# A change to a kernel

A Trainium2 kernel in Tile. Each change is traced through the code before it is run; then its result is given, and at the end why.

## The inputs

The reference program's inputs, by name, type and shape:

~~~text
L0_attn_x: float32 [8, 512, 128]
L0_attn_W_in: float32 [4, 128, 776]
L0_attn_conv_w: float32 [4, 512, 4]
L0_attn_conv_b: float32 [4, 512]
L0_attn_dt_bias: float32 [4, 8]
L0_attn_A_log: float32 [4, 8]
L0_attn_D: float32 [4, 8]
L0_attn_gate_norm_w: float32 [4, 256]
L0_attn_W_out: float32 [4, 256, 128]
L0_attn_block_norm_w: float32 [4, 128]
L0_attn_final_norm_w: float32 [128]
L0_ffn_norm_weight: float32 [128]
L0_ffn_router_w: float32 [8, 128]
L0_ffn_sw1: float32 [128, 512]
L0_ffn_sb1: float32 [512]
L0_ffn_sw2: float32 [512, 128]
L0_ffn_sb2: float32 [128]
L0_ffn_ew1: float32 [8, 128, 512]
L0_ffn_eb1: float32 [8, 512]
L0_ffn_ew2: float32 [8, 512, 128]
L0_ffn_eb2: float32 [8, 128]
L0_c: float32 [8, 128]
L0_wmod: float32 [128, 768]
~~~

## The kernel

This version passes the check below.

~~~python
from contextlib import ExitStack
import concourse.bass as bass
import concourse.tile as tile
from concourse import mybir
from concourse._compat import with_exitstack
from concourse.masks import make_identity
F32 = mybir.dt.float32
AF = mybir.ActivationFunctionType
ALU = mybir.AluOpType
AX = mybir.AxisListType
PSUM = bass.MemoryType.PSUM
P = 128
Q = 128
HD = 32
GROUP = 2
TT = 256
LEAD = 4
@with_exitstack
def adaln_mamba_moe(
    ctx: ExitStack,
    tc: tile.TileContext,
    x: bass.AP,
    W_in: bass.AP,
    conv_w: bass.AP,
    conv_b: bass.AP,
    dt_bias: bass.AP,
    A_log: bass.AP,
    D: bass.AP,
    gate_w: bass.AP,
    W_out: bass.AP,
    block_w: bass.AP,
    final_w: bass.AP,
    ffn_w: bass.AP,
    router_w: bass.AP,
    sw1: bass.AP,
    sb1: bass.AP,
    sw2: bass.AP,
    sb2: bass.AP,
    ew1: bass.AP,
    eb1: bass.AP,
    ew2: bass.AP,
    eb2: bass.AP,
    c: bass.AP,
    wmod: bass.AP,
    out: bass.AP,
):
    nc = tc.nc
    B, L, DM = x.shape
    NL, _, NPROJ = W_in.shape
    DI = W_out.shape[1]
    NH = D.shape[1]
    E, _, FH = ew1.shape
    NC = L // Q
    NB = DI // P
    NX = NB + 2
    KT = conv_w.shape[2]
    HB = P // HD
    FK = FH // P
    DT0 = NPROJ - NH
    E1 = E + 1
    T = B * L
    ER = T
    NT = (2 * T + E * (TT - 1)) // TT
    RW = DM + 2
    const = ctx.enter_context(tc.tile_pool(name="const", bufs=1))
    stay = ctx.enter_context(tc.tile_pool(name="stay", bufs=B // 2))
    small = ctx.enter_context(tc.tile_pool(name="small", bufs=4))
    norm = ctx.enter_context(tc.tile_pool(name="norm", bufs=4))
    cT = const.tile([P, B], F32, name="cT")
    wm = const.tile([P, 6 * DM], F32, name="wm")
    bw = const.tile([P, NL], F32, name="bw")
    gw = const.tile([P, NL, NB], F32, name="gw")
    cw = const.tile([P, NL, NX, KT], F32, name="cw")
    cbias = const.tile([P, NL, NX], F32, name="cbias")
    dtb = const.tile([P, NL, NH], F32, name="dtb")
    negA = const.tile([P, NL, NH], F32, name="negA")
    Dch = const.tile([P, NL, NB], F32, name="Dch")
    fw = const.tile([P, DM], F32, name="fw")
    nw = const.tile([P, 1], F32, name="nw")
    hs = {}
    with nc.allow_non_contiguous_dma(reason="small parameters, laid out once"):
        nc.scalar.dma_start(cT, c.rearrange("b d -> d b"))
        nc.scalar.dma_start(wm, wmod)
        nc.gpsimd.dma_start(bw, block_w.rearrange("l p -> p l"))
        nc.gpsimd.dma_start(cw, conv_w.rearrange("l (k p) t -> p l k t", p=P))
        nc.gpsimd.dma_start(cbias, conv_b.rearrange("l (k p) -> p l k", p=P))
    ident = const.tile([P, P], F32, name="ident")
    make_identity(nc, ident)
    ones = const.tile([P, P], F32, name="ones")
    nc.gpsimd.memset(ones, 1.0)
    upto = const.tile([P, P], F32, name="upto")
    nc.gpsimd.affine_select(
        out=upto, in_=ones, pattern=[[1, P]], compare_op=ALU.is_ge, fill=0.0, base=0, channel_multiplier=-1
    )
    unread = const.tile([P, DM], F32, name="unread")
    mhalf = const.tile([P, NC], F32, name="mhalf")
    nc.gpsimd.memset(mhalf, -0.5)
    sc = const.tile([P, B], F32, name="sc")
    nc.scalar.activation(sc, cT, AF.Silu)
    scb = const.tile([P, B, P], F32, name="scb")
    nc.vector.tensor_copy(scb, sc.unsqueeze(2).to_broadcast([P, B, P]))
    with nc.allow_non_contiguous_dma(reason="small parameters, laid out once"):
        nc.gpsimd.dma_start(
            dtb.rearrange("p l h -> p (l h)"),
            dt_bias.rearrange("l h -> (l h)").partition_broadcast(P),
        )
        nc.gpsimd.dma_start(
            negA.rearrange("p l h -> p (l h)"),
            A_log.rearrange("l h -> (l h)").partition_broadcast(P),
        )
        for q in range(HB):
            nc.gpsimd.dma_start(
                Dch[q * HD : (q + 1) * HD],
                D.rearrange("l (k q) -> q l k", q=HB)[q].partition_broadcast(HD),
            )
        nc.gpsimd.dma_start(gw, gate_w.rearrange("l (k p) -> p l k", p=P))
        nc.gpsimd.dma_start(fw, final_w.partition_broadcast(P))
        nc.gpsimd.dma_start(nw, ffn_w.unsqueeze(1))
    def step(gen):
        return gen is not None and next(gen, gen) is not gen
    def finish(gen):
        while step(gen):
            pass
    def rsqrt(dst, src, scale, eps):
        nc.gpsimd.tensor_scalar(dst, src, scale, eps, ALU.mult, ALU.add)
        nc.gpsimd.tensor_tensor(dst, dst, mhalf[:, : dst.shape[1]], ALU.pow)
    def squares(ht, ss):
        for s in range(NC):
            nc.scalar.activation(unread, ht[:, s, :], AF.Square, accum_out=ss[:, s : s + 1])
    def layernorm_mod(xt, scale, shift, ht, name):
        st = small.tile([P, NC, 6], F32, tag="st", name=f"st{name}")
        mv = small.tile([P, NC, 2], F32, tag="mv", name=f"mv{name}")
        rs = small.tile([P, NC], F32, tag="rs", name=f"rs{name}")
        for s in range(NC):
            nc.vector.bn_stats(st[:, s, :], xt[:, s, :])
        for s in range(NC):
            nc.vector.bn_aggr(mv[:, s, :], st[:, s, :])
        yield
        rsqrt(rs, mv[:, :, 1], 1.0, 1e-5)
        yield
        for s in range(NC):
            nc.vector.tensor_scalar(
                ht[:, s, :], xt[:, s, :], mv[:, s, 0:1], rs[:, s : s + 1], ALU.subtract, ALU.mult
            )
        nc.vector.tensor_mul(ht, ht, scale.unsqueeze(1).to_broadcast([P, NC, DM]))
        nc.vector.tensor_add(ht, ht, shift.unsqueeze(1).to_broadcast([P, NC, DM]))
        yield
    def rms_transposed(b, eps, wcol, name, bank, pool, rest=1):
        ht = hs[b]
        ss = small.tile([P, NC], F32, tag="ss", name=f"ss{name}")
        squares(ht, ss)
        yield
        rs = small.tile([P, NC], F32, tag="rs", name=f"rr{name}")
        rsqrt(rs, ss, 1.0 / DM, eps)
        yield
        hn = norm.tile([P, NC, DM], F32, tag="hn", name=f"hn{name}")
        for s in range(NC):
            nc.scalar.activation(hn[:, s, :], ht[:, s, :], AF.Copy, scale=rs[:, s : s + 1])
        for _ in range(rest):
            yield
        pt = bank(f"pt{name}")
        for s in range(NC):
            nc.tensor.transpose(pt[:, s * P : (s + 1) * P], hn[:, s, :], ident)
        hT = pool.tile([P, L], F32, tag="hT", name=f"hT{name}")
        nc.scalar.activation(hT, pt[:, :L], AF.Copy, scale=wcol)
        hTs[b] = hT
    hTs, hp, xp, xs = {}, {}, {}, {}
    G2 = 2 * NC
    fp = ctx.enter_context(tc.tile_pool(name="fp", bufs=1))
    fx = ctx.enter_context(tc.tile_pool(name="fx", bufs=B // 2))
    frow = ctx.enter_context(tc.tile_pool(name="frow", bufs=2))
    f2 = ctx.enter_context(tc.tile_pool(name="f2", bufs=2))
    lists = ctx.enter_context(tc.tile_pool(name="lists", bufs=1, space=bass.MemoryType.DRAM))
    rwT = fp.tile([P, E], F32, name="rwT")
    b1 = fp.tile([P, E1, FK], F32, name="b1")
    b2 = fp.tile([E1, DM], F32, name="b2")
    rank = fp.tile([P, E], F32, name="rank")
    below = fp.tile([P, P], F32, name="below")
    base = fp.tile([P, E], F32, name="base")
    tok = fp.tile([P, G2], F32, name="tok")
    blank = fp.tile([P, 2, RW], F32, name="blank")
    taken = [fp.tile([P, E], F32, name="taken0")]
    xg = lists.tile([E * ER + TT, RW], F32, name="xg")
    yg = lists.tile([2 * T + NT * TT, DM], F32, name="yg")
    mods = lists.tile([B, 4, DM], F32, name="mods")
    def prepare_experts():
        with nc.allow_non_contiguous_dma(reason="small parameters, laid out once"):
            nc.sync.dma_start(rwT, router_w.rearrange("e d -> d e"))
            nc.sync.dma_start(b1[:, :E, :], eb1.rearrange("e (k p) -> p e k", p=P))
            nc.sync.dma_start(b1[:, E, :], sb1.rearrange("(k p) -> p k", p=P))
        nc.sync.dma_start(b2[:E, :], eb2)
        nc.sync.dma_start(b2[E:, :], sb2.unsqueeze(0))
        nc.gpsimd.memset(blank, 0.0)
        exact = dict(allow_small_or_imprecise_dtypes=True)
        nc.gpsimd.iota(blank[:, :, DM + 1], pattern=[[1, 2]], base=2 * T, channel_multiplier=2, **exact)
        yield
        nc.gpsimd.iota(rank, pattern=[[-1, E]], base=E, channel_multiplier=0, **exact)
        nc.gpsimd.iota(base, pattern=[[ER, E]], base=0, channel_multiplier=0, **exact)
        yield
        nc.gpsimd.memset(taken[0], 0.0)
        nc.gpsimd.tensor_sub(below, upto, ident)
        nc.gpsimd.iota(tok, pattern=[[L, 2], [1, NC]], base=0, channel_multiplier=NC, **exact)
        yield
        pm = pbank("pmods")
        nc.tensor.matmul(pm[:B, : 4 * DM], sc, wm[:, 2 * DM :], start=True, stop=True)
        pv = pm[:B, : 4 * DM].rearrange("p (k d) -> p k d", d=DM)
        mod = norm.tile([P, NC, DM], F32, tag="hn", name="mod")
        mag = norm.tile([P, NC, DM], F32, tag="hn", name="mag")
        yield
        nc.scalar.activation(mag[:B, :2, :], pv[:, 0:4:3, :], AF.Abs)
        nc.scalar.copy(mod[:B, 1, :], pv[:, 1, :])
        nc.scalar.activation(mod[:B, 2, :], pv[:, 2, :], AF.Copy, bias=1.0)
        yield
        nc.vector.tensor_scalar(mag[:B, 2:, :], pv[:, 0:4:3, :], 0.0, 2.0, ALU.is_ge, ALU.mult)
        nc.vector.tensor_scalar_max(mag[:B, :2, :], mag[:B, :2, :], 0.25)
        for k in range(2):
            nc.vector.scalar_tensor_tensor(
                mod[:B, 3 * k, :], mag[:B, 2 + k, :], -1.0, mag[:B, k, :], ALU.add, ALU.mult
            )
        nc.vector.tensor_mul(mod[:B, 0, :], mod[:B, 0, :], fw[:B])
        yield
        nc.sync.dma_start(mods, mod[:B])
        n = 2 * TT
        for r in range(0, E * ER + TT, n):
            yield
            n = min(n, E * ER + TT - r)
            nc.sync.dma_start(
                xg[r : r + n, :].rearrange("(n p s) w -> p n (s w)", p=P, s=2),
                blank.rearrange("p s w -> p (s w)").unsqueeze(1).to_broadcast([P, n // TT, 2 * RW]),
            )
        yield
    hTx, cms, scatters, rowpools = {}, {}, [], [frow]
    def power(v, name):
        y = small.tile([P, G2], F32, tag="py", name=f"py{name}")
        t = small.tile([P, G2], F32, tag="pt", name=f"pt{name}")
        nc.scalar.activation(y, v, AF.Ln)
        nc.scalar.activation(y, y, AF.Exp, scale=-0.5)
        yield
        nc.vector.tensor_mul(t, y, y)
        nc.vector.tensor_mul(t, t, v)
        nc.vector.tensor_scalar(t, t, -0.5, 1.5, ALU.mult, ALU.add)
        nc.vector.tensor_mul(y, y, t)
        return y
    def mean_squares(h, eps, name):
        ss = small.tile([P, G2], F32, tag="pss", name=f"pss{name}")
        for j in range(G2):
            nc.scalar.activation(unread, h[:, j, :], AF.Square, accum_out=ss[:, j : j + 1])
            if j == NC - 1:
                yield
        yield
        v = small.tile([P, G2], F32, tag="pv", name=f"pv{name}")
        nc.vector.tensor_scalar(v, ss, 1.0 / DM, eps, ALU.mult, ALU.add)
        return (yield from power(v, name))
    def rejoin(g):
        md = []
        for b in (2 * g, 2 * g + 1):
            md.append(norm.tile([P, NC, DM], F32, tag="hn", name=f"md{b}"))
            nc.sync.dma_start(
                md[-1].rearrange("p k d -> p (k d)"), mods[b].rearrange("k d -> (k d)").partition_broadcast(P)
            )
        def both(k):
            for i in range(2):
                yield slice(i * NC, (i + 1) * NC), md[i][:, k, :].unsqueeze(1).to_broadcast([P, NC, DM])
        h, xt = hp[g].rearrange("p b s d -> p (b s) d"), xp[g].rearrange("p b s d -> p (b s) d")
        rs = yield from mean_squares(h, 1e-5, f"F{g}")
        for j in range(G2):
            nc.vector.scalar_tensor_tensor(
                h[:, j, :], h[:, j, :], rs[:, j : j + 1], md[j // NC][:, 0, :], ALU.mult, ALU.mult
            )
        yield
        nc.vector.tensor_add(xt, xt, h)
        st = small.tile([P, NC, 6], F32, tag="st", name=f"stF{g}")
        mv = small.tile([P, G2, 2], F32, tag="pmv", name=f"mvF{g}")
        for i in range(2):
            for s in range(NC):
                nc.vector.bn_stats(st[:, s, :], xt[:, i * NC + s, :])
            for s in range(NC):
                nc.vector.bn_aggr(mv[:, i * NC + s, :], st[:, s, :])
            if i == 0:
                yield
                st = small.tile([P, NC, 6], F32, tag="st", name=f"stG{g}")
        v = small.tile([P, G2], F32, tag="pv", name=f"pvL{g}")
        nc.vector.tensor_scalar_add(v, mv[:, :, 1], 1e-5)
        rs = yield from power(v, f"L{g}")
        off = small.tile([P, G2], F32, tag="poff", name=f"off{g}")
        nc.vector.scalar_tensor_tensor(off, mv[:, :, 0], -1.0, rs, ALU.mult, ALU.mult)
        yield
        for j in range(G2):
            nc.scalar.activation(
                h[:, j, :], xt[:, j, :], AF.Identity, bias=off[:, j : j + 1], scale=rs[:, j : j + 1]
            )
            if j == NC - 1:
                yield
        yield
        for t, m in both(2):
            nc.vector.tensor_mul(h[:, t, :], h[:, t, :], m)
        yield
        for t, m in both(1):
            nc.vector.tensor_add(h[:, t, :], h[:, t, :], m)
        yield
        rs = yield from mean_squares(h, 1e-8, f"G{g}")
        yield
        while scatters and scatters[0][0] <= g - 2:
            scatter(*scatters.pop(0)[1:])
        rows = [rowpools[-1].tile([P, G2, RW], F32, tag=f"row{c}", name=f"row{c}_{g}") for c in range(2)]
        for j in range(G2):
            nc.scalar.activation(rows[0][:, j, :DM], h[:, j, :], AF.Copy, scale=rs[:, j : j + 1])
            if j == NC - 1:
                yield
        yield
        for c in range(2):
            nc.scalar.activation(rows[c][:, :, DM + 1], tok, AF.Copy, bias=float(c * T + 2 * g * L))
        pr = None
        for i in range(2):
            pt = pbank(f"ptF{g}_{i}")
            t = slice(i * NC, (i + 1) * NC)
            for s in range(NC):
                nc.tensor.transpose(pt[:, s * P : (s + 1) * P], rows[0][:, i * NC + s, :DM], ident)
            nc.vector.tensor_copy(rows[1][:, t, :DM], rows[0][:, t, :DM])
            yield
            hT = h[:, t, :].rearrange("p s d -> p (s d)")
            nc.scalar.activation(hT, pt[:, :L], AF.Copy, scale=nw)
            hTx[2 * g + i] = hT
        yield
        pr = pbank(f"pr{g}")
        for j in range(G2):
            nc.tensor.matmul(
                pr[:, j * E : (j + 1) * E],
                hTx[2 * g + j // NC][:, j % NC * P : (j % NC + 1) * P],
                rwT,
                start=True,
                stop=True,
            )
        yield
        def t3(tag):
            return f2.tile([P, G2, E], F32, tag=tag, name=f"{tag}{g}")
        def t2(tag):
            return f2.tile([P, G2], F32, tag=tag, name=f"{tag}{g}")
        def wide(col):
            return col.unsqueeze(2).to_broadcast([P, G2, E])
        p = t3("prob")
        nc.scalar.activation(p.rearrange("p s e -> p (s e)"), pr[:, : G2 * E], AF.Exp, scale=-1.0)
        yield
        rk = rank.unsqueeze(1).to_broadcast([P, G2, E])
        nc.vector.tensor_scalar_add(p, p, 1.0)
        nc.vector.reciprocal(p, p)
        def first_largest(src, n):
            m, r, oh = t2(f"m{n}"), t2(f"r{n}"), t3(f"oh{n}")
            nc.vector.tensor_reduce(m, src, AX.X, ALU.max)
            nc.vector.tensor_tensor(oh, src, wide(m), ALU.is_equal)
            nc.vector.tensor_mul(oh, oh, rk)
            nc.vector.tensor_reduce(r, oh, AX.X, ALU.max)
            nc.vector.tensor_tensor(oh, oh, wide(r), ALU.is_equal)
            return m, oh
        m1, oh1 = first_largest(p, 1)
        rest = t3("rest")
        nc.vector.scalar_tensor_tensor(rest, oh1, -2.0, p, ALU.mult, ALU.add)
        yield
        m2, oh2 = first_largest(rest, 2)
        mx, before = t3("mx"), t3("before")
        nc.vector.tensor_add(mx, oh1, oh2)
        nc.vector.tensor_copy(before[:, 0, :], taken[g])
        for j in range(1, G2):
            nc.vector.tensor_add(before[:, j, :], before[:, j - 1, :], mx[:, j - 1, :])
        taken.append(fp.tile([P, E], F32, name=f"taken{g + 1}"))
        nc.vector.tensor_add(taken[g + 1], before[:, G2 - 1, :], mx[:, G2 - 1, :])
        pp = pbank(f"pos{g}")
        n = G2 * E
        nc.tensor.matmul(pp[:, :n], below, mx.rearrange("p s e -> p (s e)"), start=True, stop=False)
        nc.tensor.matmul(pp[:, :n], ones, before.rearrange("p s e -> p (s e)"), start=False, stop=True)
        yield
        den = t2("den")
        nc.vector.scalar_tensor_tensor(den, m1, 1e-6, m2, ALU.add, ALU.add)
        nc.vector.reciprocal(den, den)
        for c, m in enumerate((m1, m2)):
            nc.vector.tensor_mul(rows[c][:, :, DM], m, den)
        pos = rest
        nc.vector.tensor_add(
            pos, pp[:, :n].rearrange("p (s e) -> p s e", e=E), base.unsqueeze(1).to_broadcast([P, G2, E])
        )
        for c, oh in enumerate((oh1, oh2)):
            nc.vector.tensor_mul(oh, oh, pos)
            ix = rowpools[-1].tile([P, G2], mybir.dt.uint32, tag=f"ix{c}", name=f"ix{c}_{g}")
            at = t2(f"at{c}")
            nc.vector.tensor_reduce(at, oh, AX.X, ALU.add)
            nc.vector.tensor_copy(ix, at)
            for j in range(G2):
                scatters.append((g, xg, rows[c][:, j, :], ix[:, j : j + 1], "rows"))
        yield
        cm = fx.tile([P, G2, E1], F32, tag="cm", name=f"cm{g}")
        nc.vector.memset(cm[:, :, E:], 1.0)
        nc.vector.tensor_mul(p, mx, p)
        nc.vector.tensor_mul(cm[:, :, :E], p, wide(den))
        for i in range(2):
            cms[2 * g + i] = cm[:, i * NC : (i + 1) * NC, :]
        yield
    def scatter(to, of, ix, group):
        i = nc.gpsimd.indirect_dma_start(
            out=to, out_offset=bass.IndirectOffsetOnAxis(ap=ix, axis=0), in_=of, in_offset=None
        )
        tc.declare_no_dep(i.ins, group=group, reason="the rows that they write are distinct")
        tc.add_to_no_dep_group(group, i.ins)
    front = ctx.enter_context(ExitStack())
    xbp = front.enter_context(tc.tile_pool(name="xbp", bufs=5, side="right"))
    psP = front.enter_context(tc.tile_pool(name="psP", bufs=3, space=PSUM))
    def pbank(name):
        return psP.tile([P, 512], F32, tag="p", name=name)
    with ExitStack() as actx:
        wp = actx.enter_context(tc.tile_pool(name="wp", bufs=2))
        htp = actx.enter_context(tc.tile_pool(name="htp", bufs=4))
        szp = actx.enter_context(tc.tile_pool(name="szp", bufs=4))
        grp = actx.enter_context(tc.tile_pool(name="grp", bufs=3))
        one = actx.enter_context(tc.tile_pool(name="one", bufs=1))
        wk = actx.enter_context(tc.tile_pool(name="wk", bufs=2))
        w3 = actx.enter_context(tc.tile_pool(name="w3", bufs=3))
        df = actx.enter_context(tc.tile_pool(name="df", bufs=6))
        rows = actx.enter_context(tc.tile_pool(name="rows", bufs=3, space=bass.MemoryType.DRAM))
        psX = actx.enter_context(tc.tile_pool(name="psX", bufs=1, space=PSUM))
        psG = actx.enter_context(tc.tile_pool(name="psG", bufs=1, space=PSUM))
        psY = actx.enter_context(tc.tile_pool(name="psY", bufs=2, space=PSUM))
        psO = actx.enter_context(tc.tile_pool(name="psO", bufs=1, space=PSUM))
        U = NL * B
        NI = U * NC
        n = NC * NH
        Wi, Wo, dg = {}, {}, {}
        hT, sz, xbc, px, pz = {}, {}, {}, {}, {}
        vs, us, rr, ww, dts, aa, pcs, cums, edec, dtd, crow, ecum = ({} for _ in range(12))
        dV, Ms, xTs, xds, xes, pg, py, st, gs, sqs, po = ({} for _ in range(11))
        def load_weights(l):
            Wi[l] = wp.tile([P, NPROJ], F32, tag="Wi", name=f"Wi{l}")
            nc.sync.dma_start(Wi[l], W_in[l])
            Wo[l] = wp.tile([P, NB, DM], F32, tag="Wo", name=f"Wo{l}")
            nc.sync.dma_start(Wo[l], W_out[l].rearrange("(k p) m -> p k m", p=P))
        def scale_weights(l):
            dg[l] = wp.tile([P, NB, P], F32, tag="dg", name=f"dg{l}")
            for k in range(NB):
                nc.gpsimd.tensor_scalar_mul(Wo[l][:, k, :], Wo[l][:, k, :], gw[:, l, k : k + 1])
                nc.gpsimd.tensor_scalar_mul(dg[l][:, k, :], ident, Dch[:, l, k : k + 1])
        def enter(b):
            if b % 2 == 0:
                xp[b // 2] = fx.tile([P, 2, NC, DM], F32, tag="x", name=f"x{b}")
                hp[b // 2] = stay.tile([P, 2, NC, DM], F32, tag="h", name=f"h{b}")
            xs[b] = xt = xp[b // 2][:, b % 2]
            nc.sync.dma_start(xt, x[b].rearrange("(s p) d -> p s d", p=P))
            yield
            pm = pbank(f"pmA{b}")
            nc.tensor.matmul(pm[:, : 2 * DM], scb[:, b, :], wm[:, : 2 * DM], start=True, stop=True)
            md = norm.tile([P, 2, DM], F32, tag="md", name=f"mdA{b}")
            nc.scalar.copy(md[:, 0, :], pm[:, :DM])
            nc.scalar.activation(md[:, 1, :], pm[:, DM : 2 * DM], AF.Copy, bias=1.0)
            hs[b] = ht = hp[b // 2][:, b % 2]
            yield from layernorm_mod(xt, md[:, 1, :], md[:, 0, :], ht, f"A{b}")
            yield from rms_transposed(b, 1e-5, bw[:, 0:1], f"A{b}", pbank, htp)
            hT[b] = hTs.pop(b)
        def renorm(u):
            l, b = divmod(u, B)
            yield from rms_transposed(b, 1e-5, bw[:, l + 1 : l + 2], f"_{u}", pbank, htp, NC - 2)
            hT[u + B] = hTs.pop(b)
        def project_x(v, k):
            l = v // B
            px[v, k] = pbank(f"px{v}_{k}")
            c0 = DI + k * P
            nc.tensor.matmul(px[v, k][:, :L], Wi[l][:, c0 : c0 + P], hT[v], start=True, stop=True)
        def project_z(v):
            l = v // B
            for k in range(NB):
                pz[v, k] = pbank(f"pz{v}_{k}")
                nc.tensor.matmul(pz[v, k][:, :L], Wi[l][:, k * P : (k + 1) * P], hT[v], start=True, stop=True)
        def conv_first(v, k):
            l = v // B
            if k == 0:
                xbc[v] = xbp.tile([P, NX, L], F32, tag="xbc", name=f"xbc{v}")
            nc.scalar.activation(
                xbc[v][:, k, :],
                px[v, k][:, :L],
                AF.Identity,
                bias=cbias[:, l, k : k + 1],
                scale=cw[:, l, k, KT - 1 : KT],
            )
        def conv_tap(v, k, d):
            l = v // B
            nc.vector.scalar_tensor_tensor(
                xbc[v][:, k, d:],
                px[v, k][:, : L - d],
                cw[:, l, k, KT - 1 - d : KT - d],
                xbc[v][:, k, d:],
                ALU.mult,
                ALU.add,
            )
        def silu(v):
            sz[v] = szp.tile([P, NB, L], F32, tag="sz", name=f"sz{v}")
            for k in range(NB):
                nc.scalar.activation(sz[v][:, k, :], pz.pop((v, k))[:, :L], AF.Silu)
            nc.scalar.activation(xbc[v], xbc[v], AF.Silu)
        def project_dt(v):
            l = v // B
            g, bi = divmod(v, GROUP)
            pp = pbank(f"pdt{v}")
            for s in range(NC):
                nc.tensor.matmul(
                    pp[:, s * NH : (s + 1) * NH], hT[v][:, s * P : (s + 1) * P], Wi[l][:, DT0:], start=True, stop=True
                )
            if bi == 0:
                vs[g] = grp.tile([P, GROUP, n], F32, tag="v", name=f"v{g}")
            nc.vector.tensor_add(
                vs[g][:, bi, :].rearrange("p (s h) -> p s h", h=NH),
                pp[:, :n].rearrange("p (s h) -> p s h", h=NH),
                dtb[:, l, :].unsqueeze(1).to_broadcast([P, NC, NH]),
            )
        def softplus_a(g):
            us[g] = u = one.tile([P, GROUP * n], F32, tag="u", name=f"u{g}")
            nc.scalar.activation(u, vs[g].rearrange("p g n -> p (g n)"), AF.Abs)
            nc.scalar.activation(u, u, AF.Exp, scale=-1.0)
        def softplus_b(g):
            m = GROUP * n
            u = us[g]
            q = pbank(f"spb{g}").rearrange("p (k m) -> p k m", m=m)
            rec = wk.tile([P, m], F32, tag="rec", name=f"rec{g}")
            rr[g] = r = one.tile([P, m], F32, tag="r", name=f"r{g}")
            ww[g] = w = one.tile([P, m], F32, tag="w", name=f"w{g}")
            nc.vector.tensor_scalar_add(q[:, 0, :], u, 2.0)
            nc.vector.reciprocal(rec, q[:, 0, :])
            nc.vector.tensor_scalar_mul(q[:, 1, :], u, 2.0)
            nc.vector.tensor_mul(r, q[:, 1, :], rec)
            nc.vector.tensor_mul(q[:, 2, :], q[:, 1, :], rec)
            nc.vector.scalar_tensor_tensor(w, q[:, 2, :], 0.25, r, ALU.mult, ALU.mult)
        def softplus_c(g):
            m = GROUP * n
            w = ww[g]
            u = pbank(f"spc{g}")[:, :m]
            nc.vector.tensor_scalar(u, w, 1.0 / 15, 1.0 / 13, ALU.mult, ALU.add)
            nc.vector.tensor_mul(u, u, w)
            for k in range(5, 2, -1):
                to = us[g] if k == 3 else u
                nc.vector.scalar_tensor_tensor(to, u, 1.0 / (2 * k + 1), w, ALU.add, ALU.mult)
        def softplus_d(g):
            l = g * GROUP // B
            m = GROUP * n
            r, w, v = rr.pop(g), ww.pop(g), vs.pop(g).rearrange("p g n -> p (g n)")
            u = pbank(f"spd{g}")[:, :m]
            nc.vector.tensor_scalar_add(u, us.pop(g), 1.0 / 5)
            nc.vector.tensor_mul(u, u, w)
            nc.vector.scalar_tensor_tensor(u, u, 1.0 / 3, w, ALU.add, ALU.mult)
            nc.vector.scalar_tensor_tensor(u, u, 1.0, r, ALU.add, ALU.mult)
            nc.vector.scalar_tensor_tensor(u, v, 0.0, u, ALU.max, ALU.add)
            aa[g] = grp.tile([P, m], F32, tag="a", name=f"a{g}")
            nc.vector.tensor_mul(
                aa[g].rearrange("p (s h) -> p s h", h=NH),
                u.rearrange("p (s h) -> p s h", h=NH),
                negA[:, l, :].unsqueeze(1).to_broadcast([P, GROUP * NC, NH]),
            )
            dts[g] = grp.tile([P, m], F32, tag="dt", name=f"dt{g}")
            nc.vector.tensor_copy(dts[g], u)
        def sums_a(g):
            m = GROUP * n
            a = aa.pop(g)
            pcs[g] = pc = pbank(f"pc{g}")
            nc.tensor.matmul(pc[:, :m], upto, a, start=True, stop=True)
            nc.tensor.matmul(pc[:, m : 2 * m], ones, a, start=True, stop=True)
            nc.tensor.matmul(pc[:m, 2 * m : 2 * m + Q], a, upto, start=True, stop=True)
        def sums_b(g):
            m = GROUP * n
            pc = pcs.pop(g)
            cums[g] = grp.tile([P, m], F32, tag="cum", name=f"cum{g}")
            nc.vector.tensor_copy(cums[g], pc[:, :m])
            edec[g] = ed = grp.tile([P, 2, m], F32, tag="edec", name=f"edec{g}")
            nc.vector.tensor_tensor(ed[:, 0, :], pc[:, m : 2 * m], cums[g], ALU.subtract)
            ct = wk.tile([P, 2, Q], F32, tag="ct", name=f"ct{g}")
            nc.scalar.copy(ct[:m, 0, :], pc[:m, 2 * m : 2 * m + Q])
            nc.scalar.activation(ct[:m, 1, :], pc[:m, 2 * m : 2 * m + Q], AF.Exp)
            nc.scalar.activation(ed[:, 1, :], pc[:, m : 2 * m], AF.Exp)
            nc.scalar.activation(ed[:, 0, :], ed[:, 0, :], AF.Exp)
            crow[g] = rows.tile([2, m, Q], F32, tag="crow", name=f"crow{g}")
            nc.sync.dma_start(crow[g].rearrange("k n q -> n k q"), ct[:m])
            dtd[g] = grp.tile([P, m], F32, tag="dtd", name=f"dtd{g}")
            nc.gpsimd.tensor_mul(dtd[g], dts[g], ed[:, 0, :])
        def where(i):
            u, s = divmod(i, NC)
            g, bi = divmod(u, GROUP)
            return u, s, g, bi * n + s * NH
        def decay_rows(i):
            u, s, g, h0 = where(i)
            dV[i] = df.tile([P, NH, Q], F32, tag="dV", name=f"dV{i}")
            nc.sync.dma_start(dV[i], crow[g][0, h0 : h0 + NH, :].partition_broadcast(P))
            if s == 0:
                ecum[u] = wk.tile([P, NB, NC - 1, Q], F32, tag="ecum", name=f"ecum{u}")
                for k in range(NB):
                    for j in range(HB):
                        r0 = h0 + NH + k * HB + j
                        nc.sync.dma_start(
                            ecum[u][j * HD : (j + 1) * HD, k],
                            crow[g][1, r0 : h0 + n : NH, :].partition_broadcast(HD),
                        )
        def decay_diff(i):
            u, s, g, h0 = where(i)
            nc.gpsimd.tensor_tensor(
                dV[i], dV[i], cums[g][:, h0 : h0 + NH].unsqueeze(2).to_broadcast([P, NH, Q]), ALU.subtract
            )
        def decay_mask(i):
            nc.gpsimd.affine_select(
                out=dV[i],
                in_=dV[i],
                pattern=[[0, NH], [1, Q]],
                compare_op=ALU.is_ge,
                fill=-200.0,
                base=0,
                channel_multiplier=-1,
            )
        def decay_exp(i):
            nc.scalar.activation(dV[i], dV[i], AF.Exp)
        def item_slice(i):
            s = i % NC
            return slice(s * Q, (s + 1) * Q)
        def transposes(i):
            u, s, g, h0 = where(i)
            t = item_slice(i)
            w = DI if s == NC - 1 else DI + P
            pt = psX.tile([P, 512], F32, tag="x", name=f"ptx{i}")
            for k in range(w // P):
                nc.tensor.transpose(pt[:, k * P : (k + 1) * P], xbc[u][:, k, t], ident)
            xTs[i] = w3.tile([P, DI + P], F32, tag="xT", name=f"xT{i}")
            nc.scalar.copy(xTs[i][:, :w], pt[:, :w])
        def weigh(i):
            u, s, g, h0 = where(i)
            xv = xTs[i][:, :DI].rearrange("p (h d) -> p h d", d=HD)
            xds[i] = w3.tile([P, NH, HD], F32, tag="xd", name=f"xd{i}")
            nc.gpsimd.tensor_mul(xds[i], xv, dts[g][:, h0 : h0 + NH].unsqueeze(2).to_broadcast([P, NH, HD]))
            if s < NC - 1:
                xes[i] = wk.tile([P, NH, HD], F32, tag="xe", name=f"xe{i}")
                nc.gpsimd.tensor_mul(
                    xes[i], xv, dtd[g][:, h0 : h0 + NH].unsqueeze(2).to_broadcast([P, NH, HD])
                )
        def gram(i):
            u, s, g, h0 = where(i)
            t = item_slice(i)
            pg[i] = psG.tile([P, Q], F32, tag="g", name=f"pg{i}")
            nc.tensor.matmul(pg[i], xbc[u][:, NB, t], xbc[u][:, NB + 1, t], start=True, stop=True)
        def mix(i):
            Ms[i] = dV.pop(i)
            nc.vector.tensor_mul(Ms[i], Ms[i], pg.pop(i).unsqueeze(1).to_broadcast([P, NH, Q]))
        def state_out(i):
            u, s, g, h0 = where(i)
            t = item_slice(i)
            py[i] = psY.tile([P, 2 * NB, Q], F32, tag="y", name=f"py{i}")
            if s:
                for k in range(NB):
                    nc.tensor.matmul(
                        py[i][:, k, :],
                        st[i - 1][:, k * P : (k + 1) * P],
                        xbc[u][:, NB + 1, t],
                        start=(k == 0),
                        stop=True,
                        skip_group_check=True,
                    )
            if s < NC - 1:
                nc.tensor.matmul(
                    py[i][:, NB:, :],
                    xTs[i][:, DI:],
                    xes.pop(i).rearrange("p h d -> p (h d)"),
                    start=(s == 0),
                    stop=True,
                    skip_group_check=True,
                )
            xTs.pop(i)
        def state_decay(i):
            u, s, g, h0 = where(i)
            if s == NC - 1:
                return
            st[i] = wk.tile([P, DI], F32, tag="st", name=f"st{i}")
            if s:
                nc.gpsimd.tensor_mul(
                    st[i].rearrange("p (h d) -> p h d", d=HD),
                    st[i - 1].rearrange("p (h d) -> p h d", d=HD),
                    edec[g][:, 1, h0 : h0 + NH].unsqueeze(2).to_broadcast([P, NH, HD]),
                )
        def state_next(i):
            u, s, g, h0 = where(i)
            if s:
                nc.vector.tensor_mul(py[i][:, :NB, :], py[i][:, :NB, :], ecum[u][:, :, s - 1, :])
            if s == NC - 1:
                return
            new = py[i][:, NB:, :].rearrange("p k q -> p (k q)")
            if s == 0:
                nc.scalar.copy(st[i], new)
            else:
                nc.vector.tensor_add(st[i], st[i], new)
        def chunk_out(i):
            u, s, g, h0 = where(i)
            l = u // B
            t = item_slice(i)
            xd, M = xds.pop(i), Ms.pop(i)
            for k in range(NB):
                nc.tensor.matmul(
                    py[i][:, k, :],
                    dg[l][:, k, :],
                    xbc[u][:, k, t],
                    start=False,
                    stop=True,
                    skip_group_check=True,
                )
                for j in range(HB):
                    h = k * HB + j
                    nc.tensor.matmul(
                        py[i][j * HD : (j + 1) * HD, k, :],
                        xd[:, h, :],
                        M[:, h, :],
                        start=False,
                        stop=True,
                        skip_group_check=True,
                    )
        def gate(i):
            u, s, g, h0 = where(i)
            gs[i] = wk.tile([P, NB, Q], F32, tag="g", name=f"g{i}")
            nc.vector.tensor_mul(gs[i], py.pop(i)[:, :NB, :], sz[u][:, :, item_slice(i)])
        def square(i):
            sqs[i] = wk.tile([P, NB, Q], F32, tag="sq", name=f"sq{i}")
            nc.scalar.activation(sqs[i], gs[i], AF.Square)
        def project_out(i):
            l = i // NC // B
            g, sq = gs.pop(i), sqs.pop(i)
            pp = psO.tile([P, 512], F32, tag="o", name=f"po{i}")
            for k in range(NB):
                nc.tensor.matmul(pp[:, DM : DM + 1], sq[:, k, :], ones[:, 0:1], start=(k == 0), stop=(k == NB - 1))
            for k in range(NB):
                nc.tensor.matmul(pp[:, :DM], g[:, k, :], Wo[l][:, k, :], start=(k == 0), stop=(k == NB - 1))
            po[i] = pp
        def out_scale(i):
            rs = small.tile([P, 1], F32, tag="rg", name=f"rg{i}")
            nc.vector.tensor_scalar(rs, po[i][:, DM : DM + 1], 1.0 / DI, 1e-5, ALU.mult, ALU.add)
            nc.gpsimd.tensor_tensor(rs, rs, mhalf[:, 0:1], ALU.pow)
            po[i] = po[i], rs
        def out_add(i):
            pp, rs = po.pop(i)
            b, s = i // NC % B, i % NC
            nc.vector.scalar_tensor_tensor(hs[b][:, s, :], pp[:, :DM], rs, hs[b][:, s, :], ALU.mult, ALU.add)
        def item(i):
            return 0 <= i < NI
        def unit(v):
            return 0 <= v < U
        def group_stages(p, stages):
            for stage, late in stages:
                q, r = divmod(p - late, NC)
                if r == 0 and unit(q) and q % GROUP == GROUP - 1:
                    stage(q // GROUP)
        actx.enter_context(tc.manual_schedule())
        gens = {}
        EARLY = 8
        for t in range(-NC * LEAD - EARLY, NI + 4):
            if t == NC:
                gens["experts"] = prepare_experts()
            g, s = divmod(t - NC * (U - B) - 2 * NC - 2, 2 * NC)
            if t == NI - LEAD * NC:
                gens[U] = rejoin(0)
                w12 = xbp.tile([P, NX, L], F32, tag="xbc", name="w12")
                nc.sync.dma_start(w12[:, 0, :], sw1)
                nc.sync.dma_start(
                    w12[:, 1, :].rearrange("p (k o) -> p k o", o=DM), sw2.rearrange("(k p) o -> p k o", p=P)
                )
            if s == 0 and 0 < g < B // 2:
                gens[U + g] = rejoin(g)
            p = t + NC * LEAD
            v, j = divmod(p, NC)
            vc, jc = divmod(p - 1, NC)
            if (p + 2 * NC) % (NC * B) == 0 and unit(p // NC + 2):
                load_weights((p // NC + 2) // B)
            if p % (NC * B) == NC and unit(v):
                scale_weights(v // B)
            if p == NC:
                nc.scalar.activation(negA, negA, AF.Exp)
                nc.scalar.mul(negA, negA, -1.0)
            if (p + EARLY) % NC == 0 and 0 <= (p + EARLY) // NC < B:
                gens[(p + EARLY) // NC] = enter((p + EARLY) // NC)
            if t % NC == 3 and unit(t // NC - 1) and t // NC - 1 + B < U:
                gens[t // NC - 1 + B] = renorm(t // NC - 1)
            if item(t + 1):
                decay_exp(t + 1)
            if item(t):
                state_out(t)
            if item(t - 1):
                chunk_out(t - 1)
            if item(t):
                state_decay(t)
            if item(t + 1):
                weigh(t + 1)
            vz, jz = divmod(p - 5, NC)
            if jz == 0 and unit(vz):
                silu(vz)
            if item(t):
                mix(t)
            if item(t - 3):
                out_add(t - 3)
            if item(t):
                state_next(t)
            if item(t - 1):
                gate(t - 1)
                square(t - 1)
            group_stages(p, ((sums_a, 7),))
            if item(t - 2):
                project_out(t - 2)
            if item(t + 2):
                transposes(t + 2)
            if item(t + 1):
                gram(t + 1)
            if item(t + 2):
                decay_diff(t + 2)
                decay_mask(t + 2)
            if unit(vc):
                conv_tap(vc, jc, 1)
            if item(t - 2):
                out_scale(t - 2)
            if unit(vc):
                conv_tap(vc, jc, 2)
                conv_tap(vc, jc, 3)
                px.pop((vc, jc))
            for key in list(gens):
                if not step(gens[key]):
                    del gens[key]
            if j == 1 and unit(v):
                project_dt(v)
            group_stages(p, ((softplus_a, 2), (softplus_b, 3), (softplus_c, 5), (softplus_d, 6), (sums_b, 7)))
            if unit(v):
                project_x(v, j)
                conv_first(v, j)
            if j == 0 and unit(v - 1):
                project_z(v - 1)
            if item(t + 4):
                decay_rows(t + 4)
    fc = ctx.enter_context(tc.tile_pool(name="fc", bufs=1))
    fh = ctx.enter_context(tc.tile_pool(name="fh", bufs=2))
    facc = ctx.enter_context(tc.tile_pool(name="facc", bufs=B))
    rowpools.append(ctx.enter_context(tc.tile_pool(name="frow2", bufs=2)))
    psS = front.enter_context(tc.tile_pool(name="psS", bufs=2, space=PSUM))
    accs = {}
    def shared(b):
        hT = hTx[b]
        hd = fh.tile([P, FK, L], F32, tag="hds", name=f"hds{b}")
        for k in range(FK):
            ph = pbank(f"phs{b}_{k}")
            nc.tensor.matmul(ph[:, :L], w12[:, 0, k * P : (k + 1) * P], hT, start=True, stop=True)
            if k % 2:
                nc.vector.tensor_scalar(hd[:, k, :], ph[:, :L], b1[:, E, k : k + 1], 0.0, ALU.add, ALU.max)
            else:
                nc.scalar.activation(hd[:, k, :], ph[:, :L], AF.Relu, bias=b1[:, E, k : k + 1])
            yield
        while b not in cms:
            yield
        pc = pbank(f"pcm{b}")
        for s in range(NC):
            nc.tensor.matmul(pc[:E1, s * P : (s + 1) * P], cms[b][:, s, :], ident, start=True, stop=True)
        cmT = fh.tile([E1, L], F32, tag="cmT", name=f"cmT{b}")
        nc.scalar.copy(cmT, pc[:E1, :L])
        pe = psS.tile([P, NC, DM], F32, tag="d", name=f"pes{b}")
        for s in range(NC):
            t = slice(s * P, (s + 1) * P)
            for k in range(FK):
                nc.tensor.matmul(
                    pe[:, s, :], hd[:, k, t], w12[:, 1, k * P : (k + 1) * P], start=(k == 0), stop=False
                )
            nc.tensor.matmul(pe[:, s, :], cmT[:, t], b2, start=False, stop=True)
            yield
        accs[b] = facc.tile([P, NC, DM], F32, tag="acc", name=f"acc{b}")
        nc.scalar.copy(accs[b], pe)
    gbs = {}
    def fold(b):
        gbs[b] = facc.tile([P, DM], F32, tag="gb", name=f"gb{b}")
        nc.sync.dma_start(gbs[b], mods[b, 3].partition_broadcast(P))
        yield
        nc.vector.tensor_mul(accs[b], accs[b], gbs[b].unsqueeze(1).to_broadcast([P, NC, DM]))
        yield
        nc.vector.tensor_add(xs[b], xs[b], accs[b])
    exact = dict(allow_small_or_imprecise_dtypes=True)
    ahead = fc.tile([P, E, ER // TT], F32, name="ahead")
    nc.gpsimd.iota(ahead, pattern=[[0, E], [TT, ER // TT]], base=0, channel_multiplier=0, **exact)
    tiles = fc.tile([P, NT, E], F32, name="tiles")
    nc.gpsimd.iota(tiles, pattern=[[1, NT], [0, E]], base=0, channel_multiplier=0, **exact)
    tab = {}
    def tables():
        pn = pbank("pn")
        nc.tensor.matmul(pn[:, :E], ones, taken[B // 2], start=True, stop=True)
        yield
        full = fc.tile([P, E, ER // TT], F32, name="full")
        nc.vector.tensor_tensor(
            full, pn[:, :E].unsqueeze(2).to_broadcast([P, E, ER // TT]), ahead, ALU.is_gt
        )
        c = fc.tile([P, E], F32, name="c")
        nc.vector.tensor_reduce(c, full, AX.X, ALU.add)
        ends = fc.tile([P, E], F32, name="ends")
        nc.vector.tensor_copy(ends, c)
        for e in range(1, E):
            nc.vector.tensor_add(ends[:, e : e + 1], ends[:, e - 1 : e], c[:, e : e + 1])
        starts = fc.tile([P, E], F32, name="starts")
        nc.vector.tensor_sub(starts, ends, c)
        def wide(v):
            return v.unsqueeze(1).to_broadcast([P, NT, E])
        mine, past = (fc.tile([P, NT, E], F32, name=n) for n in ("mine", "past"))
        nc.vector.tensor_tensor(past, tiles, wide(ends), ALU.is_ge)
        nc.vector.tensor_tensor(mine, tiles, wide(starts), ALU.is_ge)
        nc.vector.tensor_sub(mine, mine, past)
        at, ex, row = (fc.tile([P, NT], F32, name=n) for n in ("at", "ex", "row"))
        nc.vector.tensor_reduce(ex, past, AX.X, ALU.add)
        nc.vector.tensor_tensor(past, tiles, wide(starts), ALU.subtract)
        nc.vector.tensor_mul(past, past, mine)
        nc.vector.tensor_reduce(at, past, AX.X, ALU.add)
        nc.vector.tensor_scalar_mul(row, ex, float(ER))
        nc.vector.scalar_tensor_tensor(row, at, float(TT), row, ALU.mult, ALU.add)
        nc.vector.tensor_scalar_min(ex, ex, float(E - 1))
        tab["to"] = to = fc.tile([P, 2, NT], mybir.dt.int32, name="to")
        nc.vector.tensor_copy(to[:1, 0, :], ex[:1])
        nc.vector.tensor_copy(to[:1, 1, :], row[:1])
        yield
        tab["b1"] = bs = fc.tile([P, NT, FK], F32, name="bs")
        for k in range(FK):
            nc.vector.tensor_mul(past, mine, wide(b1[:, :E, k]))
            nc.vector.tensor_reduce(bs[:, :, k], past, AX.X, ALU.add)
            yield
    def bank(name):
        return psA.tile([P, 512], F32, tag="a", name=name)
    xts, w1x, w2x, rows_in, hds = {}, {}, {}, {}, {}
    def fetch(j):
        to = tab["to"]
        e = nc.sync.value_load(to[:1, 0, j : j + 1], min_val=0, max_val=E - 1)
        r = nc.sync.value_load(to[:1, 1, j : j + 1], min_val=0, max_val=E * ER)
        w1x[j] = fw3.tile([P, FH], F32, tag="w1", name=f"w1_{j}")
        nc.sync.dma_start(w1x[j], ew1[bass.ds(e, 1)].rearrange("o d h -> d (o h)"))
        w2x[j] = fw3.tile([P, FK, DM], F32, tag="w2", name=f"w2_{j}")
        nc.sync.dma_start(w2x[j], ew2[bass.ds(e, 1)].rearrange("o (k p) d -> p (o k) d", p=P))
        def rest():
            rows_in[j] = fw3.tile([P, 2, RW], F32, tag="rows", name=f"rows{j}")
            nc.sync.dma_start(rows_in[j], xg[bass.ds(r, TT), :].rearrange("(p s) w -> p s w", s=2))
        return rest
    def turn(j):
        pt = psT.tile([P, 2, P], F32, tag="t", name=f"pt{j}")
        for s in range(2):
            nc.tensor.transpose(pt[:, s, :], rows_in[j][:, s, :DM], ident)
        xts[j] = fh.tile([P, TT], F32, tag="xt", name=f"xt{j}")
        nc.scalar.activation(xts[j], pt.rearrange("p s t -> p (s t)"), AF.Copy, scale=nw)
    def hidden(j):
        hds[j] = hd = fh.tile([P, FK, TT], F32, tag="hd", name=f"hd{j}")
        xt, w1 = xts.pop(j), w1x.pop(j)
        for half in range(2):
            ph = bank(f"ph{j}_{half}").rearrange("p (k t) -> p k t", t=TT)
            ks = range(half * FK // 2, (half + 1) * FK // 2)
            for i, k in enumerate(ks):
                nc.tensor.matmul(ph[:, i, :], w1[:, k * P : (k + 1) * P], xt, start=True, stop=True)
            for i, k in enumerate(ks):
                bias = tab["b1"][:, j, k : k + 1]
                if half:
                    nc.vector.tensor_scalar(hd[:, k, :], ph[:, i, :], bias, 0.0, ALU.add, ALU.max)
                else:
                    nc.scalar.activation(hd[:, k, :], ph[:, i, :], AF.Relu, bias=bias)
    def combine(j):
        hd, w2, rows = hds.pop(j), w2x.pop(j), rows_in.pop(j)
        pe = psD.tile([P, 2, DM], F32, tag="d", name=f"pe{j}")
        for s in range(2):
            for k in range(FK):
                nc.tensor.matmul(
                    pe[:, s, :], hd[:, k, s * P : (s + 1) * P], w2[:, k, :], start=(k == 0), stop=(k == FK - 1)
                )
        ix = fh.tile([P, 2], mybir.dt.uint32, tag="ix", name=f"ix_{j}")
        own = fh.tile([P, 2], F32, tag="own", name=f"own{j}")
        nc.vector.tensor_scalar(own, rows[:, :, DM + 1], float(2 * T), float(j * TT), ALU.is_ge, ALU.mult)
        nc.vector.tensor_add(ix, own, rows[:, :, DM + 1])
        y = fh.tile([P, 2, DM], F32, tag="y", name=f"y{j}")
        for s in range(2):
            nc.vector.tensor_scalar_mul(y[:, s, :], pe[:, s, :], rows[:, s, DM : DM + 1])
        for s in range(2):
            scatter(yg, y[:, s, :], ix[:, s : s + 1], "results")
    with tc.manual_schedule(engines={*tc.nc.engines} - {mybir.EngineType.Pool}):
        tail = list(gens.values())
        making, b = None, 0
        while True:
            for g in list(tail):
                if not step(g):
                    tail.remove(g)
            for _ in range(2):
                if scatters:
                    scatter(*scatters.pop(0)[1:])
            if making is None and b in hTx:
                making = shared(b)
                b += 1
            if making is not None and not step(making):
                making = None
            if len(taken) == B // 2 + 1 and not tab:
                tab["steps"] = tables()
            if "steps" in tab and not step(tab["steps"]):
                tab["steps"] = None
            if not tail and making is None and b == B and not scatters and tab.get("steps", 0) is None:
                break
        front.close()
        fw3 = ctx.enter_context(tc.tile_pool(name="fw3", bufs=4))
        fy = ctx.enter_context(tc.tile_pool(name="fy", bufs=B))
        psT = ctx.enter_context(tc.tile_pool(name="psT", bufs=2, space=PSUM))
        psA = ctx.enter_context(tc.tile_pool(name="psA", bufs=4, space=PSUM))
        psD = ctx.enter_context(tc.tile_pool(name="psD", bufs=2, space=PSUM))
        for rest in [fetch(j) for j in range(3)]:
            rest()
        turn(0)
        turn(1)
        hidden(0)
        folding = [fold(b) for b in range(B)]
        for j in range(NT):
            if j + 3 < NT:
                fetch(j + 3)()
            if j + 1 < NT:
                hidden(j + 1)
            if j + 2 < NT:
                turn(j + 2)
            combine(j)
            if folding and not step(folding[0]):
                del folding[0]
        y1, y2 = {}, {}
        for b in range(B):
            for c, (eng, y) in enumerate(((nc.sync, y1), (nc.scalar, y2))):
                y[b] = fy.tile([P, NC, DM], F32, tag=f"y{c}", name=f"y{c}_{b}")
                r = c * T + b * L
                eng.dma_start(y[b], yg[r : r + L, :].rearrange("(p s) d -> p s d", s=NC))
        for b in range(B):
            nc.vector.tensor_add(y1[b], y1[b], y2[b])
            nc.vector.tensor_mul(y1[b], y1[b], gbs[b].unsqueeze(1).to_broadcast([P, NC, DM]))
            nc.gpsimd.tensor_add(xs[b], xs[b], y1[b])
            nc.sync.dma_start(out[b].rearrange("(s p) d -> p s d", p=P), xs[b])
_INS = [
    "L0_attn_x",
    "L0_attn_W_in",
    "L0_attn_conv_w",
    "L0_attn_conv_b",
    "L0_attn_dt_bias",
    "L0_attn_A_log",
    "L0_attn_D",
    "L0_attn_gate_norm_w",
    "L0_attn_W_out",
    "L0_attn_block_norm_w",
    "L0_attn_final_norm_w",
    "L0_ffn_norm_weight",
    "L0_ffn_router_w",
    "L0_ffn_sw1",
    "L0_ffn_sb1",
    "L0_ffn_sw2",
    "L0_ffn_sb2",
    "L0_ffn_ew1",
    "L0_ffn_eb1",
    "L0_ffn_ew2",
    "L0_ffn_eb2",
    "L0_c",
    "L0_wmod",
]
def kernel(**inputs):
    import numpy as _np
    import concourse.bacc as _bacc
    import concourse.tile as _tile
    from concourse import mybir as _mybir
    from concourse.bass_utils import run_bass_kernel_spmd as _run
    nc = _bacc.Bacc("TRN2", target_bir_lowering=False, num_devices=1)
    arrays, args = {}, []
    for name in _INS:
        a = _np.ascontiguousarray(inputs[name])
        arrays[f"in_{name}_dram"] = a
        args.append(
            nc.dram_tensor(f"in_{name}_dram", a.shape, _mybir.dt.from_np(a.dtype), kind="ExternalInput").ap()
        )
    shape = inputs["L0_attn_x"].shape
    args.append(nc.dram_tensor("out_0_dram", shape, _mybir.dt.float32, kind="ExternalOutput").ap())
    with _tile.TileContext(nc) as tc:
        adaln_mamba_moe(tc, *args)
    r = _run(nc, [arrays], core_ids=[0])
    return r.results[0]["out_0_dram"]
~~~

## The check

Each version is built for the chip and then run in the instruction-level simulator with its race detector on. The run must end, and the outputs must be finite and agree with the reference within bounds. A version can fail by a data race, a semaphore race, a deadlock, NaN or inf, wrong values, a read of memory that it has not written, or a refusal by the build. The simulator fills memory that was never written with NaN and refuses most reads of bytes that still belong to an earlier tile. Tile gives a tile its slot at its first write; tiles of one tag take their slots in the order in which the code first writes them, while other ready work may be reordered; a deadlock over slots is found when the kernel is built. The race detector takes semaphore waits and drains, with what follows from them, as order. Queue order serves between TensorE's matmuls and transposes, except in the row-tile case below; on another engine it does not order a compute instruction's write after an earlier compute instruction's read, whatever the distance. It also counts as data races, when nothing orders them, two engines on one PSUM bank and 32-partition quadrant, reads included; two matmuls from different row tiles of one tiling mode into one bank and quadrant; and two Pool instructions in which different Q7 cores both read or both write the same 16 partitions, the cores being counted from each operand's start partition. A wait on an engine's compute instruction covers its earlier compute instructions. Most reads of SBUF or PSUM bytes last written under another tensor's name are refused, padding included.

## Change 1, to the kernel above

~~~diff
--- before.py
+++ after.py
@@ -596,16 +596,6 @@
             nc.gpsimd.tensor_tensor(
                 dV[i], dV[i], cums[g][:, h0 : h0 + NH].unsqueeze(2).to_broadcast([P, NH, Q]), ALU.subtract
             )
-        def decay_mask(i):
-            nc.gpsimd.affine_select(
-                out=dV[i],
-                in_=dV[i],
-                pattern=[[0, NH], [1, Q]],
-                compare_op=ALU.is_ge,
-                fill=-200.0,
-                base=0,
-                channel_multiplier=-1,
-            )
         def decay_exp(i):
             nc.scalar.activation(dV[i], dV[i], AF.Exp)
         def item_slice(i):
@@ -635,9 +625,13 @@
             t = item_slice(i)
             pg[i] = psG.tile([P, Q], F32, tag="g", name=f"pg{i}")
             nc.tensor.matmul(pg[i], xbc[u][:, NB, t], xbc[u][:, NB + 1, t], start=True, stop=True)
+        def gram_mask(i):
+            nc.vector.tensor_mul(pg[i], pg[i], upto)
         def mix(i):
             Ms[i] = dV.pop(i)
-            nc.vector.tensor_mul(Ms[i], Ms[i], pg.pop(i).unsqueeze(1).to_broadcast([P, NH, Q]))
+            nc.vector.scalar_tensor_tensor(
+                Ms[i], Ms[i], 1.0, pg.pop(i).unsqueeze(1).to_broadcast([P, NH, Q]), ALU.min, ALU.mult
+            )
         def state_out(i):
             u, s, g, h0 = where(i)
             t = item_slice(i)
@@ -715,12 +709,13 @@
         def square(i):
             sqs[i] = wk.tile([P, NB, Q], F32, tag="sq", name=f"sq{i}")
             nc.scalar.activation(sqs[i], gs[i], AF.Square)
+        def halve(i):
+            nc.gpsimd.tensor_add(sqs[i][:, 0, :], sqs[i][:, 0, :], sqs[i][:, 1, :])
         def project_out(i):
             l = i // NC // B
             g, sq = gs.pop(i), sqs.pop(i)
             pp = psO.tile([P, 512], F32, tag="o", name=f"po{i}")
-            for k in range(NB):
-                nc.tensor.matmul(pp[:, DM : DM + 1], sq[:, k, :], ones[:, 0:1], start=(k == 0), stop=(k == NB - 1))
+            nc.tensor.matmul(pp[:, DM : DM + 1], sq[:, 0, :], ones[:, 0:1], start=True, stop=True)
             for k in range(NB):
                 nc.tensor.matmul(pp[:, :DM], g[:, k, :], Wo[l][:, k, :], start=(k == 0), stop=(k == NB - 1))
             po[i] = pp
@@ -774,6 +769,8 @@
                 gens[t // NC - 1 + B] = renorm(t // NC - 1)
             if item(t + 1):
                 decay_exp(t + 1)
+            if item(t - 2):
+                halve(t - 2)
             if item(t):
                 state_out(t)
             if item(t - 1):
@@ -803,7 +800,8 @@
                 gram(t + 1)
             if item(t + 2):
                 decay_diff(t + 2)
-                decay_mask(t + 2)
+            if item(t + 1):
+                gram_mask(t + 1)
             if unit(vc):
                 conv_tap(vc, jc, 1)
             if item(t - 2):
~~~

### Trace

**Step 1. The diff, hunk by hunk.**
- Hunk 1 deletes `decay_mask`, a Pool `affine_select` over `dV[i]` (pool `df`, tag `dV`) with fill -200.
- Hunk 2 adds `gram_mask`: a Vector multiply of `pg[i]` (PSUM pool `psG`, one buffer) by `upto`. `mix` becomes one `scalar_tensor_tensor`, min with 1.0 and then times `pg`.
- Hunk 3 adds `halve`, a Pool add inside `sqs[i]` (pool `wk`, tag `sq`, two buffers). `project_out` now has one sum-of-squares matmul into column `DM`.
- Hunk 4 calls `halve(t - 2)` after `decay_exp(t + 1)`.
- Hunk 5 drops the `decay_mask(t + 2)` call and puts `gram_mask(t + 1)` after `decay_diff(t + 2)`.
- No pool, shape or tag grows.

**Step 2. Sizes.** `project_x(v, j)` and `conv_first(v, j)` use j in 0..NC-1 as the index into NX blocks, and `silu` reads all NX, so NC = NX = NB + 2. Each `px` holds L columns in a 512-column bank, so NC is at most 4. The PSUM pools take 3+1+1+2+1 = 8 banks, so `py` with `2 * NB * Q` columns fits one bank and NB is at most 2. `DM` is at most 128 from `4 * DM` columns in `pm`. The pass-level shapes fit NB = 2, NC = 4, L = 512, NH = 8. With NB = 2, `sqs[i][:, 1, :]` exists and the two blocks are the whole sum.

**Step 3. Is the mask the same set of elements?** The old mask kept q - p >= 0 for partition p. `upto` is built by `affine_select` with `pattern=[[1, P]]`, `channel_multiplier=-1` and `is_ge`: one where q - p >= 0, else 0. `pg[p, q]` has source position p in B's columns and target q in C's. A kept element has `dV * pg * 1`; a dropped one has `min(dV, 1) * 0`, where exp(-200) gave 0 before. The sets agree.

**Step 4. Does min change kept values?** The difference is cum[q] - cum[p]. `a` is dt times `negA`, dt is a softplus and `negA` is minus an exponential, so cum falls with q. For q >= p the exponential is at most 1 up to rounding, and min alters at most the last bits.

**Step 5. What happens to the dropped half?** For q < p the difference is positive. Take p = 127, q = 0, dt near 0.7 and |A| near 1: it is about 89, at the fp32 overflow of exp, near 88.7. Larger |A| gives +inf. Can inf meet 0? The operand order is `(Ms, Ms, 1.0, pg..., ALU.min, ALU.mult)`, so op0 acts on `Ms` and 1.0 first: min(inf, 1) = 1, then 1 * 0 = 0. The product is finite. No NaN arises before: `dV` comes in full from `crow` by DMA and `cums` is finite. ScalarE gives +Inf at overflow, not NaN. What remains is whether an inf held in `dV` between `decay_exp` and `mix` is itself objected to; the input magnitudes and any such test are not printed. The stated condition is on outputs, and `mix` is the only reader after the exponential.

**Step 6. Operand legality.** `gram_mask` reads PSUM `pg` and SBUF `upto` and writes PSUM fp32. The Trainium skill's page on PSUM allows VectorE one tensor input from PSUM and 4-byte writes; both hold. `mix` has `Ms` in SBUF and `pg` in PSUM, an immediate 1.0, output in SBUF. `halve` runs on Pool with SBUF operands only. Everything starts at partition 0, so Vector quadrant hazards and differing Q7 cores do not come up.

**Step 7. `pg` over the loop.** At t = -1: `gram(0)`, then `gram_mask(0)`. At t = 0: `mix(0)` reads and pops, then `gram(1)` takes the only slot, then `gram_mask(1)`. At t = 1: `mix(1)`. At t = NI-2: `gram(NI-1)` and its mask; at NI-1, `mix(NI-1)`; then `item(t + 1)` is false for both. The key always exists at the mask. Are the accesses ordered? Vector waits on the PE matmul for the mask, `mix` reads what the mask wrote, and the next `gram` waits for `mix` through the slot's release. Tile makes these semaphores, the same-engine read-after-write on Vector included. No other engine touches that bank.

**Step 8. Can the new Vector wait close a cycle?** The mask sits on Vector after `out_add(t-3)`, `mix(t)`, `state_next(t)` and `gate(t-1)`. PE reaches `gram(t+1)` after `state_out(t)`, `chunk_out(t-1)`, `sums_a`, `project_out(t-2)` and `transposes(t+2)`. `project_out(t-2)` needs `psO` freed by `out_add(t-3)`, which is earlier on Vector. `transposes(t+2)` needs the ScalarE copy of the previous item, issued an iteration before. `sums_a` takes a `pbank` and `aa`, from `softplus_d` in an earlier iteration; its bank's predecessors are first written, and their readers issued, above the mask except for `conv_tap`, which comes below it. Does `sums_a` then wait for a `px` whose taps come later? With three `p` banks this wait would come from the third-last bank; PE already has `sums_a` above the taps. At p mod NC = 3 the previous iteration allocated `px(v,2)` last, and its taps are those below the mask; it is the most recent bank, not the third-last. Before it came `px(v,1)`, whose taps are already issued, and generator banks. So the oldest is free of that iteration's taps. No cycle.

**Step 9. `sq`.** `square(t-2)` is issued at iteration t-1. At t, `halve(t-2)` reads and rewrites block 0 in place, elementwise with equal patterns; then `square(t-1)` fills the other slot; then `project_out(t-2)` reads. `sqs[t]` reuses the slot at t+1, after PE's read. First trip t = 2, item 0; last t = NI+1, item NI-1, with the loop running to NI+3. Pool waits for ACT work of the previous iteration, whose inputs are PE and Pool work issued earlier still: no cycle.

**Step 10. The accumulation group in `project_out`.** Column `DM` is written with `start=True, stop=True`. The following `g` matmul at k = 0 starts again and clears bits only, leaving data; k = 1 adds in columns 0..DM-1. `out_scale` then reads the sum of both squared blocks over 256 channels, times `1.0 / DI`. Its value changes only in addition order.

**Step 11. The removed block's neighbours.** `decay_exp(t+1)` now follows `decay_diff(t+1)` from the iteration before; that is a tracked Pool-to-ACT dependence on the same `dV`. Nothing waited for the mask by name.

**Step 12. Weighing.** Order, slots, operands and arithmetic close. The riskiest new access is `mix` on an unmasked exponential that can be inf; it is closed by `ALU.min` standing before `ALU.mult` and the zeros of `gram_mask`. The remaining risk is an objection to an intermediate inf in `dV`, which ranks first among failures. The forecast is a pass.

Verdict before the run: it passes the check (chance of passing: 73 in 100).

### Result

The version produced NaN or inf.

~~~text
NonfiniteError: dt.float32@dV0_573_set:[[1024, 128], [1, 1024]]_acted has 5395 nonfinite elements, 4.116058349609375%
~~~

## Trying a fix

Step 5 found it, and step 12 ranked it first: the message names item 0's tile `dV0`, 128 partitions of 1024 (NH times Q), with 5395 nonfinite elements after `decay_exp`. The difference must be capped before the exponential; capping inside the subtraction adds no second Pool pass.

~~~diff
--- before.py
+++ after.py
@@ -594,7 +594,8 @@
         def decay_diff(i):
             u, s, g, h0 = where(i)
-            nc.gpsimd.tensor_tensor(
-                dV[i], dV[i], cums[g][:, h0 : h0 + NH].unsqueeze(2).to_broadcast([P, NH, Q]), ALU.subtract
-            )
+            for h in range(NH):
+                nc.gpsimd.tensor_scalar(
+                    dV[i][:, h, :], dV[i][:, h, :], cums[g][:, h0 + h : h0 + h + 1], 0.0, ALU.subtract, ALU.min
+                )
         def decay_exp(i):
             nc.scalar.activation(dV[i], dV[i], AF.Exp)
~~~

Every exponent is now at most 0, so `decay_exp` stores values between 0 and 1; kept elements change by rounding at most, and `gram_mask` still zeroes the rest. The eight Pool instructions per item cover disjoint columns on the same partitions, and `decay_exp` still waits for them. The new risks are Pool's handling of a column scalar beside an immediate with `ALU.min`, and a second fault that the early stop hid. Chance of passing: 86 in 100.

The patched version passed the check.

The run confirms that capping the difference at 0.0 before `decay_exp` removes the nonfinite values; it was not run on a chip. This cures the overflow and keeps the mask on the Gram product, `halve` and one Pool pass over the data. It gives up one instruction per item for one per head. `ALU.min` in `mix` now has nothing to cap, and no run tested the patch without it.

## Why change 1 failed

The rule comes from the message: an activation's result is tested, not only the kernel's outputs. A guard against overflow therefore has to stand before the exponential. Before the change `fill=-200.0` in `decay_mask` did that for q < p, where exp(-200) is 0.

On a chip (not run) min(inf, 1) is 1 and 1 × 0 is 0, so by the code's arithmetic `Ms` stays finite and likely only the checker objects.

The trace in hindsight. Step 5 went wrong. It reached the overflow and then set it aside with "The stated condition is on outputs". The check does ask for finite outputs, but its failure list names "NaN or inf" without limiting it to outputs, so it gave no ground to exempt `dV` after `decay_exp`. The step also called the input magnitudes unprinted and stopped, although the removed `fill=-200.0` and the new `ALU.min` with 1.0 pointed at large positive values, and its own example already came to about 89.

Step 12 ranked an objection to an intermediate inf first among failures, yet forecast a pass. Step 5 also states as fact that ScalarE gives +Inf at overflow; the run shows nonfinite elements and not which kind. Step 8 names `px(v,1)` and "generator banks" as what came before `px(v,2)` but leaves out the `spd` bank that `softplus_d` takes in the iteration before `sums_a`; its readers are already issued on Vector, so the conclusion stands. Step 9 gives the inputs of the ScalarE work as PE and Pool work, but `square` reads `gs`, which `gate` writes on Vector; `gate(t - 2)` is issued just before `square(t - 2)`, so that conclusion stands too.

To carry over. Where a mask moves from before an exponential to after it, work out the largest unmasked argument against the fp32 limit, and count an inf in the intermediate tile as a failure under a checker that tests values on the way, even if a later min and a zero remove it.
